# A change to a kernel

A Trainium2 kernel in raw Bass. Each change is traced through the code before it is run; then its result is given, and at the end why.

## The inputs

The reference program's inputs, by name, type and shape:

~~~text
L0_attn_x: float32 [8, 512, 128]
L0_attn_proj_mat: float32 [8, 128]
L0_attn_Wq: float32 [128, 128]
L0_attn_bq: float32 [128]
L0_attn_Wk: float32 [128, 128]
L0_attn_bk: float32 [128]
L0_attn_Wv: float32 [128, 128]
L0_attn_bv: float32 [128]
L0_attn_Wo: float32 [128, 128]
L0_attn_bo: float32 [128]
L0_ffn_W1: float32 [8, 128, 512]
L0_ffn_b1: float32 [8, 512]
L0_ffn_W2: float32 [8, 512, 128]
L0_ffn_b2: float32 [8, 128]
L0_ffn_Wr: float32 [128, 8]
L0_ffn_br: float32 [8]
~~~

## The kernel

This version passes the check below. Parts that the changes do not touch are left out, as marked.

~~~python
import math
from contextlib import ExitStack
import concourse.bass as bass
from concourse import mybir
F32 = mybir.dt.float32
U32 = mybir.dt.uint32
BF16 = mybir.dt.bfloat16
F32R = mybir.dt.float32r
F16 = mybir.dt.float16
ALU = mybir.AluOpType
ACT = mybir.ActivationFunctionType
AX = mybir.AxisListType
P = 128
BATCH, LEN = 8, 512
LT = LEN // P
TILES = BATCH * LT
HEADS, DH = 16, 8
HG = 4
G = HEADS // HG
PADH = P // G
FEAT = 128
PARTS = 2
SPL = PARTS * PARTS
BO_PARTS = 3
PADW = PADH + DH
STK = SPL * G * DH
EXP, HID, HT = 8, 512, 4
UC = 1024
UNITS = 2 * HG * G * LEN // UC
HALF = UNITS // 2
RING = 3
KV_STEP = [4, 5, 6, 7, 8, 9, 10, 11]
KV_LAST = [5, 5, 6, 7, 8, 9, 10, 11]
N_WLOADS = 12
N_SETUP = 4
BO_STEPS = 10
POOL_SQ = (1, 3, 4, 6, 8, 10, 12)
TURN = 1.0 / (2.0 * math.pi * math.sqrt(DH))
MAGIC = 12582912.0
TWO_PI = 6.2831850051879883
EPS = 1e-5
KV_SCALE = 1.0 / FEAT
MAGIC_LAST = 0.5 - 1.0 / 256
TOPK = 2
ROWS = BATCH * LEN
REGION = ROWS + P
XW = P + 3
N_TILES = 72
RUN = 71
UNROLL = 8
RING_X = UNROLL
# ... lines 52 to 57 stand in the diff
NOW = WROW - AT_W1
EARLY_TILES = 40
EARLY_BATCHES = 6
BIAS_E = EXP // 2
ADDS_ON_DVE = (0, 1, 2, 3, 5, 15, 16, 24, 25, 26, 27, 28, 29, 30, 31, 32)
SENDS_AT = 24
READS_AT = 4
SUMS_ON_PE = (4, 6, 7)
LAST_CUT = 3
def slot(phase, u):
    return (UNITS * phase + u) % RING
def before(u, pool):
    return sum((x in POOL_SQ) == pool for x in range(u))
def build(nc, x, proj, Wq, bq, Wk, bk, Wv, bv, Wo, bo, W1, b1, W2, b2, Wr, br,
          c_ident, c_negi, c_mask, c_iota, c_base, c_tile, c_tri, c_tok, c_pad, out):
    parts_dram = nc.dram_tensor("parts_dram", [BATCH, 2, PARTS, P, LEN], F32).ap()
    routed_dram = nc.dram_tensor("routed_dram", [(EXP + 1) * REGION, XW], F32).ap()
    expert_dram = nc.dram_tensor("expert_dram", [TOPK * ROWS + N_TILES * P, P], F32).ap()
    x_rows = x.rearrange("b (p t) d -> b p t d", t=LT)
    out_rows = out.rearrange("b (p t) d -> b p t d", t=LT)
    ctx = ExitStack()
    with ctx:
        def sb(name, shape, dt=F32):
            return ctx.enter_context(nc.sbuf_tensor(name, shape, dt))
        def sem(name):
            return ctx.enter_context(nc.semaphore(name))
        ident = sb("ident", [P, P])
        negi = sb("negi", [P, P], F16)
        mask = sb("mask", [P, G])
        w_raw = sb("w_raw", [P, 4, P])
        wo_perm = sb("wo_perm", [P, P])
        wT = sb("wT", [P, 3, P])
        woT = sb("woT", [P, P])
        bqk = sb("bqk", [2, P])
        bqk_p = sb("bqk_p", [2, P])
        bqk_t = sb("bqk_t", [P, 2])
        bv_raw = sb("bv_raw", [P, P])
        bv_bc = sb("bv_bc", [P, LT, P])
        bo_bc = sb("bo_bc", [P, P])
        pr = sb("pr", [STK, FEAT])
        pr_part = sb("pr_part", [STK, FEAT], F32R)
        proj_stk = sb("proj_stk", [STK, G, FEAT], F32R)
        wr_s = sb("wr_s", [P, EXP])
        br_bc = sb("br_bc", [P, EXP])
        iota = sb("iota", [P, EXP])
        base = sb("base", [P, EXP])
        base_0 = sb("base_0", [P, EXP])
# ... lines 105 to 118 left out
        slot_m = sb("slot_m", [P, LT, EXP])
# ... lines 120 to 140 left out
        kvT = sb("kvT", [P, 2, FEAT])
# ... lines 142 to 191 left out
        misc = ctx.enter_context(nc.psum_tensor("misc", [P, 2, 512], F32))
        banks = [ang[:, i // 2, (i % 2) * 512:(i % 2) * 512 + 512] for i in range(6)] + \
                [misc[:, i, :] for i in range(2)]
# ... lines 195 to 197 left out
        s = {n: sem(n) for n in (
# ... lines 199 to 201 left out
            "xT_mm", "xT_ev", "q_mm", "q_ev", "k_mm", "k_ev", "v_mm", "v_ev", "split", "parts_out",
            "kvT_mm", "kvT_ev", "kv_mm", "kv_ev", "v_sum_mm", "v_sum_ok", "c_raw_ok", "c_ev", "bv_in", "bv_ok", "out_mm", "out_ev", "wo_mm",
            "y_ok", "bo_ok", "ln_stat", "ln_aggr", "ln_eps", "ln_pow", "ln_shift", "xn_ok", "xr_mm", "xr_ev",
            "lg_mm", "lg_ok", "top_ok", "idx_ok", "no_ok", "off_ok", "hot_ok", "picked", "meta", "rk_mm", "slot_ok", "based",
# ... lines 206 to 218 left out
        def wait(eng, name, per, b, off):
            sm = s[name] if isinstance(name, str) else name
            if isinstance(b, int):
                if per * b + off > 0:
                    eng.wait_ge(sm, per * b + off)
            else:
                eng.wait_ge(sm, b * per + off)
# ... lines 226 to 242 left out
        def sum_at(n, part):
            bank = banks[SUMS_ON_PE.index(n) + (part.start > 0)]
            return bank[:, part.start * P:part.stop * P]
        def summed_rows(n, t):
            if n not in SUMS_ON_PE:
                return y_back[:, n, 0, t, :]
            bank = banks[SUMS_ON_PE.index(n) + (n == BATCH - 1 and t >= LAST_CUT)]
            return bank[:, t * P:(t + 1) * P]
# ... lines 251 to 274 left out
        def _(sp):
            sp.dma_start(w_raw[:, 0, :], Wk).then_inc(s["k_in"], 16)
            sp.dma_start(w_raw[:, 1, :], Wq).then_inc(s["qv_in"], 16)
            for q in range(SPL):
                sp.dma_start(pr[q * DH * G:(q + 1) * DH * G, :], proj.unsqueeze(1).broadcast_to([DH, G, FEAT]))\
# ... lines 280 to 291 left out
            def read(b, side, hg):
                hold(sp, "angles", UNITS, b, HALF * side + 2 * hg + 2 - UNITS)
                rows = parts_dram[b, side].rearrange("i (d h) n -> (i d) (h n)", d=DH)
                src = rows[:, hg * G * LEN:(hg + 1) * G * LEN].rearrange("r (g n) -> r g n", g=G)
                half = PARTS * DH * G
                for j in range(PARTS):
                    sp.dma_start(stk[j * half:(j + 1) * half, side, hg, :].bitcast(F32), src).then_inc(stk_in[side][hg], 16)
# ... lines 299 to 303 left out
            for side in range(2):
                write(0, side)
                for hg in range(HG):
                    if side or hg:
                        read(0, side, hg)
# ... lines 309 to 312 left out
            for dst, src in ((iota[:, :], c_iota.partition_broadcast(P)), (base[:, :], c_base.partition_broadcast(P)),
# ... lines 314 to 328 left out
            def second_side(b):
                for hg in range(HG):
                    at_unit(b, READS_AT + hg)
                    read(b, 1, hg)
                    if hg and b < BATCH - 1:
                        load_expert(3 * (b - 1) + hg - 1)
            def next_batch(b):
# ... lines 336 to 339 left out
                for hg in range(2, HG):
                    at_unit(b - 1, 10 + hg)
                    read(b, 0, hg)
# ... lines 343 to 386 left out
        def _(pe):
# ... lines 388 to 391 left out
            def x_T(b, *free):
                pe.wait_ge(x_rows_in[b], 16)
                if free:
                    wait(pe, *free)
                for t in range(LT):
                    mm = pe.transpose(misc[:, 0, t * P:(t + 1) * P], x_of(b)[:, t, :], ident[:, :])
                mm.then_inc(s["xT_mm"], 1)
            def project(side, bank, b, *free):
                wait(pe, "xT_ev", 1, b, 1)
                wait(pe, *free)
                pe.matmul(misc[:, bank, :], wT[:, side, :], xT[:, :], start=True, stop=True)\
                    .then_inc(s["kq"[side] + "_mm"], 1)
            def v_product(b, bank, *free):
                wait(pe, *free)
                for t in range(LT):
                    mm = pe.matmul(misc[:, bank, t * P:(t + 1) * P], xT[:, t * P:(t + 1) * P], wT[:, 2, :],
                                   start=True, stop=True)
                mm.then_inc(s["v_mm"], 1)
# ... lines 410 to 417 left out
            def wo_turn():
                pe.wait_ge(s["pad_ok"], 2)
                pe.wait_ge(s["xT_ev"], 2)
                pe.transpose(misc[:, 0, 0:P], wo_perm[:, :], ident[:, :])
                pe.wait_ge(s["b1_in"], 16)
                pe.transpose(misc[:, 0, P:P + EXP * HT], b1_raw[:, :], ident[0:EXP * HT, 0:EXP * HT])\
# ... lines 424 to 434 left out
            def angles(b, ph, u):
                side, hg, half = u // HALF, u % HALF // 2, u % 2
# ... lines 437 to 440 left out
                elif half == 0:
                    wait(pe, stk_in[side][hg], 16 * PARTS, b, 16 * PARTS)
                wait(pe, "sines", UNITS, b, u - RING + 1)
                a = ang[:, slot(ph, u), :]
                if side == 0:
                    for t in range(2):
                        tok = (2 * half + t) * P
                        mm = pe.matmul(a[:, t * 512:(t + 1) * 512], stk[:, 0, hg, tok:tok + P],
                                       proj_stk[:, :, :].rearrange("p g m -> p (g m)"),
                                       start=True, stop=False, skip_group_check=True)
                else:
                    for t in range(2):
                        mm = pe.matmul(a[:, t * 512:(t + 1) * 512], proj_stk[:, 2 * half + t, :],
                                       stk[:, 1, hg, :], start=True, stop=False, skip_group_check=True)
                mm.then_inc(s["angles"], 1)
            def reduce_turns(b, ph, u):
                wait(pe, "rounded", UNITS, b, u + 1)
                for t in range(2):
                    mm = pe.matmul(ang[:, slot(ph, u), t * 512:(t + 1) * 512], negi[:, :],
                                   turns[:, u % 2, t * 512:(t + 1) * 512], start=False, stop=True,
                                   skip_group_check=True)
                mm.then_inc(s["reduced"], 1)
            def squared(b, u):
                wait(pe, "sq_v", UNITS - len(POOL_SQ), b, before(u + 1, False))
                wait(pe, "sq_p", len(POOL_SQ), b, before(u + 1, True))
            def kv_product(b, u, *free):
                hg, half = u // 2, u % 2
                squared(b, u)
                if u == 0:
                    wait(pe, "v_ev", 1, b, 1)
                    wait(pe, *free)
                for t in range(2):
                    for g in range(G):
                        at = (t * G + g) * FEAT
                        mm = pe.matmul(misc[32 * g:32 * g + 32, 0, 0:2 * FEAT].rearrange("p (a m) -> p a m", a=2),
                                       v_pad[:, 2 * half + t, g, hg * PADH:(hg + 1) * PADH],
                                       feats[:, u, :, at:at + FEAT],
                                       start=(u == 0 and t == 0), stop=(u == HALF - 1 and t == 1),
                                       skip_group_check=True)
                mm.then_inc(s["kvT_mm"], 1)
            def v_total(b, *free):
                wait(pe, *free)
                pe.matmul(misc[:, 1, P:P + 2], wT[:, 2, :], x_sum[:, b % 2, :], start=True, stop=True,
                          skip_group_check=True).then_inc(s["v_sum_mm"], 1)
            def kv_turn(b):
                wait(pe, "kvT_ev", 1, b, 1)
# ... lines 487 to 493 stand in the diff
                else:
# ... lines 495 to 501 stand in the diff
                                   start=(hg == 0 and a == 0), stop=(hg == HG - 1 and a == 1),
                                   skip_group_check=True)
                if a == 1:
                    mm.then_inc(s["out_mm"], 1)
            def wo_product(b):
                wait(pe, "out_ev", 1, b, 1)
                pe.wait_ge(s["bo_ok"], BO_STEPS)
                pe.matmul(misc[:, 1, :].rearrange("p (t d) -> p t d", t=LT), ones_3[:, :],
                          bo_3[:, :].unsqueeze(1).broadcast_to([2 * PADH + 1, LT, P]),
                          start=True, stop=False, skip_group_check=True)
                for t in range(LT):
                    mm = pe.matmul(misc[:, 1, t * P:(t + 1) * P], outT[:, t * P:(t + 1) * P], woT[:, :],
                                   start=False, stop=(t == LT - 1), skip_group_check=True)
                mm.then_inc(s["wo_mm"], 1)
            def rows_T(b, *free):
                wait(pe, "xn_ok", 1, b, 1)
                wait(pe, *free)
                for t in range(LT):
                    mm = pe.transpose(misc[:, 1, t * P:(t + 1) * P], rows_s[:, t, 0:P], ident[:, :])
                mm.then_inc(s["xr_mm"], 1)
            def logits(b, *free):
                wait(pe, "xr_ev", 1, b, 1)
                wait(pe, *free)
                for t in range(LT):
# ... lines 526 to 535 stand in the diff
                    pe.matmul(o[:, t * EXP:n], ones_b[:, :], picks[:, 0:n - t * EXP],
                              start=False, stop=False, skip_group_check=True)
                for t in range(LT):
                    mm = pe.matmul(o[:, n:n + EXP], ones_b[:, :], picks[:, t * EXP:(t + 1) * EXP],
                                   start=False, stop=(t == LT - 1), skip_group_check=True)
                mm.then_inc(s["rk_mm"], 1)
            def bias_partial(h, *free):
                pe.wait_ge(s["w2_in"], 16 * EXP)
                pe.wait_ge(s["b1_ok"], 1)
                wait(pe, *free)
                for x_e in range(h * BIAS_E, (h + 1) * BIAS_E):
                    at = (x_e % BIAS_E) * P
                    for j in range(HT):
                        b1_col = b1_s[:, x_e * HT + j:x_e * HT + j + 1]
                        mm = pe.matmul(misc[32 * j:32 * j + 32, 0, at:at + P], b1_col.broadcast_to([P, 32]),
                                       experts[:, x_e, j * P:(j + 1) * P],
                                       start=True, stop=True, skip_group_check=True)
                mm.then_inc(s["bp_mm"], 1)
            def bias_final(h, *free):
                pe.wait_ge(s["bp_ev"], h + 1)
                wait(pe, *free)
                pe.matmul(misc[:, 1, :], part_32[:, :].broadcast_to([P, P]), bias_part[h], start=True, stop=True)\
                    .then_inc(s["b2_mm"], 1)
            def body(b, ph):
                first = isinstance(b, int) and b == 0
                last = isinstance(b, int) and b == BATCH - 1
                for u in range(UNITS):
                    angles(b, ph, u)
                    if not (first and u == 0):
                        reduce_turns(b, ph, u - 1)
                    if u == 0 and not first:
                        out_product(b - 1, 2, 0)
                    if last and u == 0:
                        bias_partial(0, "v_ev", 1, b, 1)
                    if u == 1 and not last:
                        x_T(b + 1, *(("q_ev", 1, b, 1) if first else ("v_ev", 1, b, 1)))
                    if first and u == 3:
                        wo_turn()
                    if u == 1 and not first:
                        out_product(b - 1, 2, 1)
                    if u == 2 and not first:
                        out_product(b - 1, 3, 0)
                    if u == 3 and not first:
                        out_product(b - 1, 3, 1)
                    if last and u in (6, 7):
                        bias_final(u - 6, *(("y_ok", 1, b, 0) if u == 6 else ("b2_ok", 1, 0, 1)))
                    if last and u == 2:
                        bias_partial(1, "bp_ev", 1, 0, 1)
                    for step in (k for k, at in enumerate(KV_LAST if last else KV_STEP) if at == u):
                        kv_product(b, step, *(("raw_ev", 1, b, 3) if first else ("bp_ev", 1, 0, 2) if last
                                                             else ("xT_ev", 1, b, 2)))
                    if u == 4 and not first:
                        wo_product(b - 1)
                    if u == 6 and not last:
                        project(0, 1, b + 1, *(("v_ev", 1, b, 1) if first else ("y_ok", 1, b, 0)))
                    if u == 7 and not last:
                        project(1, 1, b + 1, "k_ev", 1, b, 2)
                    if u == 8 and not first:
                        rows_T(b - 1, *(("b2_ok", 1, 0, 2) if last else ("q_ev", 1, b, 2)))
                    if u == 9:
                        v_total(b, *(("q_ev", 1, b, 2) if first else ("xr_ev", 1, b, 0)))
                        if not first:
                            logits(b - 1, "xr_ev", 1, b, 0)
# ... lines 599 to 614 stand in the diff
            pe.wait_ge(s["setup"], N_SETUP)
            sequences(body)
            e = BATCH
            def x_turn(i, r):
                wait(pe, x_in_sem[r % RING_X], 16, i, 16 * (r // RING_X) + 16)
                wait(pe, "xT_e", UNROLL, i, r - 1)
                if i == 0 and r < 2:
                    pe.wait_ge(s["sines"], UNITS * BATCH - 1)
                pe.transpose(xT_bank[r % 2][:, 0:P], xg[:, r % RING_X, 0:P], ident[:, :]).then_inc(s["xT_t"], 1)
            def first_layer(i, r):
                wait(pe, "xT_e", UNROLL, i, r + 1)
                wait(pe, "w_ok", UNROLL, i, r + 1)
                wait(pe, "h_e", UNROLL, i, r - 1)
                if i == 0 and r < 2:
                    pe.wait_ge(s["sines"], UNITS * BATCH)
                for j in range(HT):
                    mm = pe.matmul(h_bank[r % 2][:, j * P:(j + 1) * P], w_now[:, r % W_RING, j * P:(j + 1) * P],
                                   xgT[:, r % 2, :], start=True, stop=True)
                mm.then_inc(s["h_t"], 1)
            def second_layer(i, r, x_e):
                wait(pe, "h_e", UNROLL, i, r + 1)
                wait(pe, "y_e", UNROLL, i, r - 1)
                for j in range(HT):
                    mm = pe.matmul(y_bank[r % 2][:, 0:P], hidT[:, r % 2, j * P:(j + 1) * P],
                                   expert(x_e)[:, j * P:(j + 1) * P],
                                   start=(j == 0), stop=(j == HT - 1))
                mm.then_inc(s["y_t"], 1)
            def steps(n, i, r):
                if n < RUN:
                    first_layer(i, r)
                if n == 0:
                    wo_product(e - 1)
                if n == 9:
                    rows_T(e - 1, "y_ok", 1, e, 0)
# ... lines 649 to 655 stand in the diff
                    x_turn(i, r + 2)
                if n + 1 < RUN:
                    if n + 1 == EARLY_TILES:
                        pe.wait_ge(s["tab_ok"], 4)
                    of_tile.append(entry(mybir.EngineType.PE, n + 1))
            pe.wait_ge(s["tab_ok"], 2)
            of_tile = [entry(mybir.EngineType.PE, 0)]
            reduce_turns(e, e % RING, -1)
            out_product(e - 1, 2, 0)
            out_product(e - 1, 2, 1)
            x_turn(0, 0)
            x_turn(0, 1)
            out_product(e - 1, 3, 0)
            out_product(e - 1, 3, 1)
            tile_steps(steps)
            pe.wait_ge(s["xT_e"], RUN)
            pe.wait_ge(s["h_e"], RUN)
            for n in SUMS_ON_PE:
                pe.wait_ge(y_in_sem[n], 32)
                for part in sum_parts(n):
                    for k in range(TOPK):
                        mm = pe.matmul(sum_at(n, part), ident[:, :],
                                       y_back[:, n, k, part, :].rearrange("p t d -> p (t d)"),
                                       start=(k == 0), stop=(k == TOPK - 1))
                mm.then_inc(s["sum_mm"], 1)
        @block.scalar
        def _(act):
            def out_evac(b):
                wait(act, "out_mm", HG, b, HG)
                wait(act, "c_ev", 1, b, 1)
                wait(act, "wo_mm", 1, b, 0)
                act.activation(outT[:, :], misc[:, 1, :], ACT.Identity, bias=c_sum[:, :]).then_inc(s["out_ev"], 1)
            def proj_evac(b, side, bank):
                wait(act, "kq"[side] + "_mm", 1, b, 1)
                wait(act, "split", 2, b, side - 1)
                wait(act, "parts_out", 32, b, 16 * side - 16)
                act.activation(parts[:, side, 0, :], misc[:, bank, :], ACT.Identity,
                               bias=bqk_t[:, side:side + 1], scale=TURN)
                act.activation(qk_f[:, side, :], misc[:, bank, :], ACT.Identity,
                               bias=bqk_t[:, side:side + 1], scale=TURN).then_inc(s["kq"[side] + "_ev"], 1)
            def sines(b, ph, u):
                wait(act, "reduced", UNITS, b, u + 1)
                if u < HALF:
                    wait(act, "out_mm", HG, b, u // 2 + 1 - HG)
                else:
                    wait(act, "kvT_mm", HALF, b, u - HALF + 1)
# ... lines 702 to 705 left out
            def rows_evac(b):
                wait(act, "xr_mm", 1, b, 1)
                act.activation(xr_T[:, :], misc[:, 1, :], ACT.Copy).then_inc(s["xr_ev"], 1)
            of_tile = []
            def bias_evac(h):
                act.wait_ge(s["bp_mm"], h + 1)
                act.wait_ge(s["v_mm"], BATCH)
                act.activation(bias_part[h], misc[:, 0, :], ACT.Copy).then_inc(s["bp_ev"], 1)
# ... lines 714 to 738 left out
            def body(b, ph):
                first = isinstance(b, int) and b == 0
                last = isinstance(b, int) and b == BATCH - 1
                for u in range(UNITS):
# ... lines 743 to 747 left out
                    if u == 3 and not first:
# ... lines 749 to 751 left out
                    if u == 8 and not first:
# ... lines 753 to 801 left out
        def _(dve):
# ... lines 803 to 808 left out
            def x_evac(b):
# ... lines 810 to 812 left out
                dve.tensor_scalar(xT[:, :], misc[:, 0, :], 1.0, 0.0, ALU.mult, ALU.add,
                                  accum_out=x_sum[:, b % 2, 0:1]).then_inc(s["xT_ev"], 1)
            def permuted(w, bank, col):
                dve.tensor_copy(wT[:, w, :].rearrange("p (d h) -> p d h", d=DH),
                                bank[:, col:col + P].rearrange("p (h d) -> p d h", d=DH))
# ... lines 818 to 847 left out
            block = [STK, G, FEAT]
# ... lines 849 to 875 left out
            def v_total_evac(b):
                wait(dve, "v_sum_mm", 1, b, 1)
                dve.wait_ge(s["bv_ok"], 1)
                dve.tensor_scalar(v_sum[:, :], misc[:, 1, P:P + 1], -2.0 * KV_SCALE, bv_col[:, :],
                                  ALU.mult, ALU.add).then_inc(s["v_sum_ok"], 1)
            def kvT_evac(b):
                wait(dve, "kvT_mm", HALF, b, HALF)
                wait(dve, "v_sum_ok", 1, b, 1)
                dve.tensor_scalar(kvT[:, 1, :], misc[:, 0, FEAT:2 * FEAT], 4.0, v_sum[:, :], ALU.mult, ALU.add)
                dve.tensor_copy(kvT[:, 0, :], misc[:, 0, 0:FEAT]).then_inc(s["kvT_ev"], 1)
            def kv_evac(b):
                wait(dve, "kv_mm", 1, b, 1)
                wait(dve, "out_mm", HG, b, 0)
                dve.tensor_copy(dense(kv_pad[:, :, :, :].rearrange("p a g w -> p (a g) w")),
                                misc[:, 0, 0:2 * P].rearrange("p (g a d) -> p g a d", a=HG, d=DH))\
                    .then_inc(s["kv_ev"], 1)
            def c_evac(b):
                wait(dve, "kvT_ev", 1, b, 1)
                dve.tensor_reduce(c_raw[:, :], kvT[:, 1, :], AX.X, ALU.add).then_inc(s["c_raw_ok"], 1)
                wait(dve, "c_raw_ok", 1, b, 1)
                wait(dve, "out_ev", 1, b, 0)
                dve.tensor_scalar(c_sum[:, :], c_raw[:, :], -0.5, None, ALU.mult).then_inc(s["c_ev"], 1)
            def v_evac(b, bank):
                wait(dve, "v_mm", 1, b, 1)
                dve.scalar_tensor_tensor(out=dense(v_pad[:, :, :, :].rearrange("p t g w -> p (t g) w")),
                                         in0=misc[:, bank, :].rearrange("p (g a d) -> p g a d", a=HG, d=DH),
                                         scalar=KV_SCALE,
                                         in1=bv_bc[:, :, :].rearrange("p t (g a d) -> p (t g) a d", a=HG, d=DH),
                                         op0=ALU.mult, op1=ALU.add).then_inc(s["v_ev"], 1)
            def statistics(b):
                wait(dve, "y_ok", 1, b, 1)
                for t in range(LT):
                    ins = dve.bn_stats(stats[:, t, :], y[:, t, :])
                ins.then_inc(s["ln_stat"], 1)
            def moments(b):
                hold(dve, "ln_stat", 1, b, 1)
                for t in range(LT):
                    ins = dve.bn_aggr(mv[:, t, :], stats[:, t, :])
                ins.then_inc(s["ln_aggr"], 1)
            def take_logits(b):
                wait(dve, "lg_mm", 1, b, 1)
                dve.tensor_tensor(lg[:, :, :], misc[:, 1, 0:LT * EXP].rearrange("p (t e) -> p t e", e=EXP),
                                  over(br_bc[:, :].unsqueeze(1), tile8), ALU.add).then_inc(s["lg_ok"], 1)
            def largest(b):
                hold(dve, "lg_ok", 1, b, 1)
                for t in range(LT):
                    ins = dve.max(top8[:, t, :], lg[:, t, :])
                ins.then_inc(s["top_ok"], 1)
            def which(b):
                hold(dve, "top_ok", 1, b, 1)
                for t in range(LT):
# ... lines 927 to 940 stand in the diff
                with nc.allow_low_precision(reason="one whole number among zeros, kept exactly"):
                    dve.tensor_reduce(slots[:, :, :], slot_k[:, :, :, :], AX.X, ALU.add).then_inc(s["slots_ok"], 1)
            def residual(b):
                wait(dve, "wo_mm", 1, b, 1)
                dve.wait_ge(x_rows_in[b], 16)
                dve.wait_ge(s["wload"], 16 * N_WLOADS)
                dve.tensor_tensor(y[:, :, :], misc[:, 1, :].rearrange("p (t d) -> p t d", t=LT), x_of(b), ALU.add)\
                    .then_inc(s["y_ok"], 1)
            def wo_evac():
                dve.wait_ge(s["raw_T"], 3)
                b1_T = misc[:, 0, P:P + EXP * HT]
                dve.tensor_copy(b1_s[:, :], b1_T)
                dve.tensor_scalar(experts[:, :, AT_B1:WROW], b1_T.rearrange("p (e j) -> p e j", e=EXP), -1.0, None,
                                  ALU.mult).then_inc(s["b1_ok"], 1)
                dve.tensor_copy(woT[:, :], misc[:, 0, 0:P]).then_inc(s["raw_ev"], 1)
            def bias_add(h):
                dve.wait_ge(s["b2_mm"], h + 1)
                dve.wait_ge(s["b2_in"], 16)
                b2_h = experts[:, h * BIAS_E:(h + 1) * BIAS_E, AT_B2:AT_B1]
                dve.tensor_tensor(b2_h, misc[:, 1, :].rearrange("p (e d) -> p e d", e=BIAS_E), b2_h, ALU.add)\
                    .then_inc(s["b2_ok"], 1)
            n_rt = [0]
            def rchain(ins):
                n_rt[0] += 1
                ins.then_inc(s["rt"], 1)
                dve.wait_ge(s["rt"], n_rt[0])
            late_n = N_TILES - EARLY_TILES
            def counted(bias):
                rchain(dve.tensor_tensor(cnt, base[:, :], base_0[:, :], ALU.subtract))
                rchain(dve.tensor_scalar(cnt, cnt, 1.0 / P, bias, ALU.mult, ALU.add))
                rchain(dve.tensor_scalar(whole, cnt, MAGIC, -MAGIC, ALU.add, ALU.add))
            def add_shifted(dst, prev, d):
                dve.tensor_copy(dst[:, 0:d], prev[:, 0:d])
                rchain(dve.tensor_tensor(dst[:, d:EXP], prev[:, d:EXP], prev[:, 0:EXP - d], ALU.add))
            def ended_by(n, ends):
                cube = [P, n, EXP]
                rchain(dve.tensor_tensor(ended[:, 0:n, :], over(tile_no[:, 0:n].unsqueeze(2), cube),
                                         over(ends.unsqueeze(1), cube), ALU.is_ge))
            def late_counts():
                dve.wait_ge(s["tab_ok"], 2)
                dve.wait_ge(s["based"], BATCH)
                dve.tensor_copy(ends_u[:, :], base[:, :]).then_inc(s["pads_at"], 1)
                counted(MAGIC_LAST)
            def late_gains():
                rchain(dve.tensor_tensor(full, whole, used, ALU.subtract))
                dve.tensor_copy(gain[:, EXP - 1:EXP], whole[:, EXP - 1:EXP])
                rchain(dve.tensor_tensor(gain[:, 0:EXP - 1], whole[:, 0:EXP - 1], used[:, 1:EXP], ALU.subtract))
            def late_sums():
                add_shifted(cum_a, full, 1)
                add_shifted(cum_b, cum_a, 2)
            def late_sum_4():
                add_shifted(cum_a, cum_b, 4)
            late = (slice(None), slice(0, late_n))
            late_cube = [P, late_n, EXP]
            def late_ends():
                ended_by(late_n, cum_a)
            def late_experts():
                rchain(dve.tensor_reduce(e_f[late], ended[late], AX.X, ALU.add))
            def late_steps():
                rchain(dve.tensor_tensor(ended[late], ended[late], over(gain.unsqueeze(1), late_cube), ALU.mult))
            def late_starts():
                rchain(dve.tensor_reduce(start_f[late], ended[late], AX.X, ALU.add))
            def late_rows():
                rchain(dve.tensor_scalar(first_at, used, float(P), None, ALU.mult))
                rchain(dve.tensor_tensor(start_f[late], tile_no[late], start_f[late], ALU.subtract))
                rchain(dve.tensor_scalar(start_f[late], start_f[late], float(P), first_at[:, 0:1], ALU.mult, ALU.add))
            def late_table():
                e_l, s_l, r_l, in_use = e_f[late], start_f[late], row_f[late], ended[:, 0:late_n, 0]
                rchain(dve.tensor_scalar(in_use, e_l, float(EXP), None, ALU.is_lt))
                rchain(dve.tensor_tensor(s_l, s_l, in_use, ALU.mult))
                rchain(dve.scalar_tensor_tensor(out=r_l, in0=e_l, scalar=float(REGION), in1=s_l,
                                                op0=ALU.mult, op1=ALU.add))
                rchain(dve.tensor_scalar(e_w[:, EARLY_TILES:N_TILES], e_l, float(EXP - 1), None, ALU.min))
                dve.tensor_copy(tab_row[:, EARLY_TILES:N_TILES], r_l).then_inc(s["tab_ok"], 1)
                dve.tensor_copy(tab_e[:, EARLY_TILES:N_TILES], e_w[:, EARLY_TILES:N_TILES]).then_inc(s["tab_ok"], 1)
            LAST_ROUND = ((7, bias_add), (8, bias_add))
            BEFORE_ROUND = ((6, moments), (10, take_logits), (13, move_base))
            AFTER_ROUND = ((5, residual), (10, largest))
            AFTER_SQUARE = ((5, statistics), (10, which), (12, take_ranks), (13, slot_numbers))
            def body(b, ph):
                first = isinstance(b, int) and b == 0
                last = isinstance(b, int) and b == BATCH - 1
                for u in range(UNITS):
                    for step, piece in (() if first else BEFORE_ROUND):
                        if u == step:
                            piece(b - 1)
                    for step, piece in (LAST_ROUND if last else ()):
                        if u == step:
                            piece(u - LAST_ROUND[0][0])
# ... lines 1030 to 1035 stand in the diff
                        if u == step:
                            piece(b - 1)
                    if u == 14:
                        c_evac(b)
                    if not (first and u < 2):
                        square(b, u - 2)
                    for step, piece in (() if first else AFTER_SQUARE):
                        if u == step:
                            piece(b - 1)
                    if u == 1 and not last:
                        x_evac(b + 1)
                    if first and u == 1:
                        late_setup()
                        dve.wait_ge(s["v_zero"], 2)
                        dve.wait_ge(s["consts"], 2 + LT)
# ... lines 1051 to 1058 stand in the diff
            e = BATCH
            square(e, -2)
            square(e, -1)
            LAST_PIECES = ((1, residual), (2, statistics), (3, moments), (12, take_logits), (13, largest), (14, which),
                           (19, take_ranks), (20, move_base), (22, slot_numbers))
            LATE_TABLE = ((21, late_counts), (23, late_gains), (24, late_sums), (25, late_sum_4), (25, late_ends),
                          (27, late_experts), (28, late_steps), (29, late_starts), (31, late_rows), (32, late_table))
            def x_evac_tile(i, r):
                wait(dve, "xT_t", UNROLL, i, r + 1)
                wait(dve, "h_t", UNROLL, i, r - 1)
                dve.tensor_copy(xgT[:, r % 2, :], xT_bank[r % 2][:, 0:P]).then_inc(s["xT_e"], 1)
            def relu(i, r):
                wait(dve, "h_t", UNROLL, i, r + 1)
                wait(dve, "y_t", UNROLL, i, r - 1)
                cube = [P, HT, P]
                dve.tensor_tensor(hidT[:, r % 2, :].rearrange("p (j n) -> p j n", j=HT),
                                  h_bank[r % 2].rearrange("p (j n) -> p j n", j=HT),
                                  over(w_now[:, r % W_RING, HID + P:NOW].unsqueeze(2), cube), ALU.max)\
                    .then_inc(s["h_e"], 1)
            def targets(i, q):
                at = slice(q * QUAD, (q + 1) * QUAD)
                now = 2 * QUAD * i + q * QUAD
                cols = (lambda v: v[:, now:now + QUAD].unsqueeze(2)) if isinstance(now, int) \
                    else (lambda v: v[:, bass.ds(now, QUAD)].unsqueeze(2))
                for r in range(q * QUAD, (q + 1) * QUAD):
                    wait(dve, x_in_sem[r], 16, i, 16)
                    wait(dve, y_sem[r], 16, i, -16)
                wait(dve, "gate_ok", TOPK, i, q + 1 - TOPK)
                dve.tensor_tensor(first_pick[:, at, :], xg[:, at, P:P + 1], cols(e_w), ALU.is_equal)
                dve.scalar_tensor_tensor(out=spare[:, at, :], in0=xg[:, at, P:P + 1], scalar=0.0, in1=cols(spare_f),
                                         op0=ALU.is_lt, op1=ALU.mult).then_inc(s["pick1"], 1)
                wait(dve, "pick1", TOPK, i, q + 1)
                dve.scalar_tensor_tensor(out=gap[:, at, :], in0=first_pick[:, at, :], scalar=-0.5,
                                         in1=xg[:, at, P + 2:XW], op0=ALU.add, op1=ALU.mult).then_inc(s["gap_ok"], 1)
                wait(dve, "gap_ok", TOPK, i, q + 1)
                dve.scalar_tensor_tensor(out=first_pick[:, at, :], in0=first_pick[:, at, :], scalar=-float(ROWS),
                                         in1=xg[:, at, P + 1:P + 2], op0=ALU.mult, op1=ALU.add)\
                    .then_inc(s["pick2"], 1)
                wait(dve, "pick2", TOPK, i, q + 1)
                to = slice(at.start + i % 2 * UNROLL, at.stop + i % 2 * UNROLL)
                dve.tensor_tensor(y_at[:, to, :], first_pick[:, at, :], spare[:, at, :], ALU.add)\
                    .then_inc(s["y_at_ok"], 1)
            def output(i, r):
                wait(dve, "y_t", UNROLL, i, r + 1)
                wait(dve, "xbg_ok", UNROLL, i, r + 1)
                wait(dve, y_sem[r], 16, i, 0)
                dve.scalar_tensor_tensor(out=y_row[:, r, :], in0=y_bank[r % 2][:, 0:P], scalar=gate[:, r, :],
# ... lines 1106 to 1161 left out
        def _(pool):
# ... lines 1163 to 1170 left out
            def rsqrt(per, n, base):
                wait(pool, "ln_aggr", per, n, base + 1)
                pool.tensor_tensor(rstd[:, :], mv[:, :, 1], eps_t[:, :], ALU.add).then_inc(s["ln_eps"], 1)
                wait(pool, "ln_eps", per, n, base + 1)
                pool.tensor_tensor(shift[:, :], zero_t[:, :], mv[:, :, 0], ALU.subtract)
                pool.tensor_tensor(rstd[:, :], rstd[:, :], half_t[:, :], ALU.pow).then_inc(s["ln_pow"], 1)
                wait(pool, "ln_pow", per, n, base + 1)
# ... lines 1178 to 1214 left out
            def early_counts():
                pool.wait_ge(s["split"], 2 * BATCH)
                pool.wait_ge(s["based"], EARLY_BATCHES)
                chain(pool.tensor_tensor(cnt, base[:, :], base_0[:, :], ALU.subtract))
# ... lines 1219 to 1256 left out
            def body(b, ph):
                first = isinstance(b, int) and b == 0
                last = isinstance(b, int) and b == BATCH - 1
                for u in range(UNITS):
                    if not (first and u < 2):
                        square(b, u - 2)
                    if u == 6 and not first:
# ... lines 1264 to 1270 left out
                    if first and u == 4:
                        bo_parts()
                    if u == 11 and not first:
                        chosen(b - 1)
                    if u == 13 and not first:
                        slots_of_picks(b - 1)
                    if u in (14, 15) and not first:
# ... lines 1278 to 1295 left out
            def slots_of_picks(b):
                wait(pool, "slot_ok", 1, b, 1)
                for k in range(TOPK):
                    ins = pool.tensor_tensor(slot_k[:, k, :, :], hot[:, k, :, :], slot_m[:, :, :], ALU.mult)
# ... lines 1300 to 1376 left out
~~~

## The check

Each version is built for the chip and then run in the instruction-level simulator with its race detector on. The run must end, and the outputs must be finite and agree with the reference within bounds. A version can fail by a data race, a semaphore race, a deadlock, NaN or inf, wrong values, a read of memory that it has not written, or a refusal by the build. The simulator fills memory that was never written with NaN and refuses most reads of bytes that still belong to an earlier tile.

## Change 1, to the kernel above

~~~diff
--- before.py
+++ after.py
@@ -52,6 +52,7 @@
 QUAD = UNROLL // 2
 AHEAD = 2
 SEND_LAG = 3
+AT_RANKS = 2 * FEAT + EXP
 AT_W1, AT_B2, AT_B1 = HID, 2 * HID, 2 * HID + P
 WROW = AT_B1 + HT
 W_RING = 4
@@ -487,7 +488,7 @@
                 for a in range(2):
                     mm = pe.transpose(misc[:, 0, a * P:(a + 1) * P], kvT[:, a, :], ident[:, :])
                 mm.then_inc(s["kv_mm"], 1)
-            def out_product(b, hg, a, *free):
+            def out_product(b, hg, a):
                 u = HALF + 2 * hg
                 if a == 0:
                     wait(pe, "sines", UNITS, b, u + 2)
@@ -495,7 +496,6 @@
                     squared(b, u + 1)
                 if hg == 0 and a == 0:
                     wait(pe, "kv_ev", 1, b, 1)
-                    wait(pe, *free)
                 for g in range(G):
                     mm = pe.matmul(misc[32 * g:32 * g + 32, 1, :], kv_pad[:, a, g, hg * PADH:(hg + 1) * PADH],
                                    feats[:, 2 * hg + g // 2, a, (g % 2) * LEN:(g % 2 + 1) * LEN],
@@ -526,10 +526,10 @@
                     mm = pe.matmul(misc[:, 1, t * EXP:(t + 1) * EXP], xr_T[:, t * P:(t + 1) * P], wr_s[:, :],
                                    start=True, stop=True)
                 mm.then_inc(s["lg_mm"], 1)
-            def ranks(b, *free):
+            def ranks(b, bank, *free):
                 wait(pe, "picked", 1, b, 1)
                 wait(pe, *free)
-                o = misc[:, 1, :]
+                o = misc[:, bank, AT_RANKS:]
                 n = LT * EXP
                 pe.matmul(o[:, 0:n], tri[:, :], picks[:, :], start=True, stop=False, skip_group_check=True)
                 for t in range(1, LT):
@@ -599,16 +599,16 @@
                     if u == 12:
                         kv_turn(b)
                         if not first:
-                            ranks(b - 1, "lg_ok", 1, b, 0)
+                            ranks(b - 1, 0, "kvT_ev", 1, b, 1)
                     if u == 13:
-                        out_product(b, 0, 0, *(("q_ev", 1, b, 2) if first else ("based", 1, b, 0)))
+                        out_product(b, 0, 0)
                         out_product(b, 0, 1)
                     if u == 14:
                         out_product(b, 1, 0)
                     if u == 15:
                         out_product(b, 1, 1)
                         if not last:
-                            v_product(b + 1, 0, "kv_ev", 1, b, 1)
+                            v_product(b + 1, 0, *(("kv_ev", 1, b, 1) if first else ("based", 1, b, 0)))
             first_heads(0)
             v_product(0, 1, "k_ev", 0, 0, 1)
             first_heads(1)
@@ -649,7 +649,7 @@
                 if n == 11:
                     logits(e - 1, "xr_ev", 1, e, 0)
                 if n == 18:
-                    ranks(e - 1, "lg_ok", 1, e, 0)
+                    ranks(e - 1, 1, "lg_ok", 1, e, 0)
                 if 1 <= n <= RUN:
                     second_layer(*back(i, r, 1), of_tile[n - 1])
                 if n + 2 < RUN:
@@ -927,14 +927,16 @@
                     ins = dve.max_index(idx8[:, t, :], top8[:, t, :], lg[:, t, :])
                 ins.then_inc(s["idx_ok"], 1)
             n_picks = LT * EXP
+            def ranks_of(b):
+                return misc[:, int(b == BATCH - 1), AT_RANKS:]
             def take_ranks(b):
                 wait(dve, "rk_mm", 1, b, 1)
                 wait(dve, "based", 1, b, 0)
-                dve.tensor_tensor(slot_m[:, :, :], misc[:, 1, 0:n_picks].rearrange("p (t e) -> p t e", e=EXP),
+                dve.tensor_tensor(slot_m[:, :, :], ranks_of(b)[:, 0:n_picks].rearrange("p (t e) -> p t e", e=EXP),
                                   over(base[:, :].unsqueeze(1), tile8), ALU.add).then_inc(s["slot_ok"], 1)
             def move_base(b):
                 wait(dve, "slot_ok", 1, b, 1)
-                dve.tensor_tensor(base[:, :], misc[:, 1, n_picks:n_picks + EXP], base[:, :], ALU.add)\
+                dve.tensor_tensor(base[:, :], ranks_of(b)[:, n_picks:n_picks + EXP], base[:, :], ALU.add)\
                     .then_inc(s["based"], 1)
             def slot_numbers(b):
                 wait(dve, "slotk_ok", 1, b, 1)
@@ -1030,6 +1032,8 @@
                     if u == 10:
                         v_total_evac(b)
                     round_turns(b, ph, u)
+                    if u == 12:
+                        kv_evac(b)
                     if u == 11:
                         kvT_evac(b)
                     for step, piece in (() if first else AFTER_ROUND):
@@ -1051,8 +1055,6 @@
                         v_evac(0, 1)
                     if first and u == 3:
                         wo_evac()
-                    if u == 12:
-                        kv_evac(b)
                     if u == 15 and not last:
                         v_evac(b + 1, 0)
             sequences(body)
~~~

### Trace

**Step 1. The hunks in order.**
- `AT_RANKS = 2 * FEAT + EXP` = 264.
- `out_product` loses `*free`, so the waits on `q_ev` (first batch) and `based` (later ones) at u == 13 go. It writes bank 1 of `misc`.
- `ranks` gains `bank` and writes `misc[:, bank, AT_RANKS:]`. In `body` it uses bank 0 with a wait on `kvT_ev`; at n == 18 it uses bank 1 with `lg_ok`.
- `v_product(b + 1, 0)` waits for `kv_ev` in the first batch and for `based` otherwise.
- `ranks_of(b)` selects bank 1 for b == 7 and bank 0 otherwise. `take_ranks` and `move_base` read through it.
- `kv_evac(b)` moves up, from after `take_ranks` at u == 12 to directly after `round_turns`.

**Step 2. Shapes and bank limits.** n = LT * EXP = 32, so the matmuls write columns 264..295 and 296..303 of a 512-column fp32 bank. The open slice has 248 columns and 40 are used. The DVE reads `[:, 0:32]` and `[:, 32:40]` of the same slice. The writer uses bank 0 for sequences 0..6 (bodies 1..7) and bank 1 for sequence 7. `ranks_of(b - 1)` gives 0 for sequences 0..6, and 1 for 7 in `LAST_PIECES`. Locations agree for integer indices. Whether a middle index is symbolic, and what `int(b == BATCH - 1)` then yields, depends on `sequences`, which is left out.

**Step 3. Accumulation bits in bank 0.** Does the `start=True` of `ranks` damage an open group? The `kv_product` group ended at step 7, and `kvT_evac` read it before `kv_turn`. The transposes are complete results that accumulate nothing. The clear removes bits, not data, so columns 0..255 keep the transposes. In `ranks`, columns 296..303 have clear bits when first written with `start=False`, so they overwrite, then add three times. Values are sound.

**Step 4. Removed waits before `out_product(b, 0, 0)`.** Bank 1 was last used by `v_total` and `logits`.
- First batch: `v_total` already made the PE wait for `q_ev` at 2, so that removal costs nothing.
- The read of column 128 by `v_total_evac` raises `v_sum_ok`, which `kvT_evac` waits for. `kvT_ev` then gates `kv_turn`, `kv_mm` gates `kv_evac`, and `kv_ev` gates `out_product`.
- The logits read raises `lg_ok`. `largest(b - 1)` holds on it in the DVE stream at u == 10, before `kv_evac` at u == 12.
- Ranks in bodies 1..7 no longer sit in bank 1, so `based` is not needed there.

Bank 1 is ordered.

**Step 5. Reuse of bank 0 by `v_product(b + 1, 0)`.** It writes columns 0..511. In body 1, `based` >= 1 covers `move_base(0)`; in body 6, `based` >= 6 covers `move_base(5)`. `move_base` follows a wait on `slot_ok`, so the `take_ranks` read is complete too. Dropping `kv_ev` is covered because `out_product(b, 0, 0)` made the PE wait for `kv_ev` at b + 1. In body 7 there is no `v_product`. This reuse is closed.

**Step 6. Can the earlier `kv_evac` deadlock?** In body 1 it waits for `kv_mm` >= 2 and `out_mm` >= 4. `out_mm` reaches 4 at u == 3, where hg = 3 ends. `kv_turn(1)` needs `kvT_ev` >= 2, which the DVE gives at u == 11. Before it on the PE, `reduce_turns(11)` needs round 11, also earlier on the DVE. `angles(12)` needs `sines` up to unit 9, and those need at most two `kvT_mm` steps of this batch. `ranks(0)` stands after `kv_turn`, so a late `picked` does not hold `kv_mm`. The parts of `round_turns` and `sines` left out are not changed. No cycle appears.

**Step 7. Who touches bank 0 between `kv_turn` and the end of `kv_evac`?** The PE issues, in body 1:
- `kv_turn(1)`: transposes into `misc[:, 0, 0:256]`, then `kv_mm` becomes 2;
- `ranks(0, 0, "kvT_ev", 1, b, 1)`: waits `picked` >= 1 and `kvT_ev` >= 2, then matmuls into `misc[:, 0, 264:304]` on all four quadrants.

`kv_turn` has already waited for `kvT_ev` >= 2, so this new wait adds nothing. The DVE issues `kv_evac(1)`: waits `kv_mm` >= 2 and `out_mm` >= 4, then `tensor_copy` reads `misc[:, 0, 0:2 * P]` on all partitions, then raises `kv_ev`.

Is there an edge from the copy to the rank matmuls? `ranks` waits for neither `kv_ev` nor anything after it on the DVE. `picked` comes from picks of sequence 0; its incrementing line is left out, but `chosen(b - 1)` stands at u == 11 on Pool and depends on logits rather than on this copy. An edge through `kv_ev` there would be new and nothing printed suggests one. Is there an edge from the matmuls to the copy? `rk_mm` is waited for only in `take_ranks`, which now stands after `kv_evac` in the DVE stream. Neither direction is ordered.

The column ranges 0..255 and 264..303 are disjoint, yet the bank and the quadrants are the same. The Trainium skill's PSUM page says that a TensorE write and a VectorE read of one bank and quadrant at once collide even at disjoint columns, with wrong data for the reader, and that guards go by bank and quadrant.

**Step 8. Does the time really overlap?** `kv_mm` releases the DVE copy of 256 columns. The same moment leaves the PE free for eight small rank matmuls whenever `picked` is already up. If `picked` is late, the matmuls may fall inside or after the copy. Before the change, `ranks` wrote bank 1 while this copy read bank 0, so the conflict is new. It occurs in bodies 1..7; the first body issues no `ranks`.

**Step 9. A comparison inside bank 1.** `v_total(b)` and `logits(b - 1)` follow each other on the PE in one bank at u == 9. At u == 10 `take_logits` waits for `lg_mm` before `v_total_evac` reads, so that pair is ordered. The old place of `kv_evac`, after `take_ranks`, would have given the analogous order through `rk_mm`; the moved block gives it up.

**Step 10. The tail.** `ranks(7, 1, ...)` follows `logits` with `lg_ok` >= 8 and writes bank 1, which `take_ranks(7)` reads after `rk_mm` >= 8. The earlier uses of bank 1 are ordered by `y_ok`, `xr_ev` and `lg_ok`. The new columns stay in the bank `logits` already uses.

**Step 11. Weighing.** Values, bits, bank reuse and progress hold. The one fault is the unordered pair of `kv_evac` reading bank 0 and `ranks` writing bank 0, met first in body 1. The forecast is a PSUM bank conflict. The remaining doubt is whether the detector judges by bank or only by bytes, and whether a late `picked` separates the two accesses in simulated time.

Verdict before the run: it fails with a data race (chance of passing: 27 in 100).

### Result

The version failed with a data race.

~~~text
PsumBankConflict: PSUM bank conflict (core 0): DVE READ(misc) and the earlier PE WRITE(misc) both use PSUM bank 6, partitions 0-31, and nothing orders them: the earlier instruction is PE instruction #335 and engine DVE is only synchronized with PE instructions through #327.
Prior Instruction I-2239 :  PE Matmult out=[dt.float32@misc_set+296:[[1024, 128], [1, 8]]] in=[dt.float16@picks_set+24:[[32, 128], [1, 8]], dt.float16@ones_b_set:[[128, 128], [1, 128]]] start_tensor_calc=False stop_tensor_calc=True tile_size=(128, 128) tile_position=(0, 0)  update:S[rk_mm]++1
Current Instruction I-10172 : DVE TensorCopy wait:S[out_mm]>=4 out=[dt.float32@kv_pad_set:[[1280, 128], [40, 32], [1, 8]]] in=[dt.float32@misc_set:[[1024, 128], [1, 256]]]  update:S[kv_ev]++1
~~~

## Trying a fix

Step 7 found it: PE #335, writing `misc_set+296` and raising `rk_mm`, is the last `ranks` matmul; the DVE copy raising `kv_ev` is `kv_evac`, ordered only through #327. `ranks` must wait for `kv_ev`; the reverse order would let `ranks` clash with `kv_evac`'s earlier position.

~~~diff
--- before.py
+++ after.py
@@ -600,5 +600,5 @@
                         kv_turn(b)
                         if not first:
-                            ranks(b - 1, 0, "kvT_ev", 1, b, 1)
+                            ranks(b - 1, 0, "kv_ev", 1, b, 1)
                     if u == 13:
                         out_product(b, 0, 0)
~~~

The rank matmuls now start only after the copy has finished reading bank 0. A deadlock is the new risk, but `kv_evac` needs only `kv_mm` from the `kv_turn` just before and the older `out_mm`, and `take_ranks` stands after it on the DVE. `based` still guards the next `v_product`. Left-out lines, such as the tail's bank assignment, could hide a second conflict, but the later `rounded` wait likely covers it. A pass is likely. Chance of passing: 90 in 100.

The patched version passed the check.

The pass confirms that a wait on `kv_ev` orders the copy before the rank matmuls (the patched version was not run on a chip). It cures the fault and keeps the new bank and the moved `kv_evac`. But "the reverse order would let `ranks` clash" is false: `kv_evac` back behind `take_ranks` would be ordered through `rk_mm`, undoing the move. The forecast guessed at the tail's left-out banks, and the pass does not show whether the `rounded` wait covers anything there.

## Why change 1 failed

The rule comes from the Trainium skill's PSUM page: order between engines is owed per bank and quadrant, even at disjoint columns. There a TensorE write during a VectorE read raises `PSUM_COLLISION`, and the reader mostly gets wrong data, so on a chip the run would go wrong whenever the two accesses overlap in time (not run). Before the change, `ranks` used bank 1, and `kv_evac` also followed `take_ranks`, which waits for `rk_mm`.

The trace in hindsight. The forecast before the first run was right. Steps 7 and 9 decided it and hold: neither direction was ordered, and the move gave up the order through `rk_mm`. The result settles both doubts of step 11: the detector judges by bank, since the columns it names start at 296 and the copy ends at 255, and it objects to a missing order, not to a particular timing of `picked`. It also bears out body 1 as the first place. Step 4 leaned on `hold`, and step 7 on where `picked` is raised, both left out. Step 2's doubt about symbolic indices in `ranks_of` is not settled by the message; the patched version, which keeps `ranks_of`, built and passed.

To carry over. When a matmul result moves to spare columns of another PSUM bank, or an evacuation moves ahead of a semaphore wait, list every access of the other engines to that bank and quadrant and find, for each, a wait or a chain of waits that orders it against the moved access, whatever the columns.
